# A change to a kernel

A Trainium2 kernel in raw Bass. Each change is traced through the code before it is run; then its result is given, and at the end why.

## The kernel

This version passes the check below. Parts that the changes do not touch are left out, as marked.

~~~python
import concourse.bass as bass
from concourse import mybir
from contextlib import ExitStack, contextmanager
F32 = mybir.dt.float32
F16 = mybir.dt.float16
BF16 = mybir.dt.bfloat16
FP8 = mybir.dt.float8e4
I32 = mybir.dt.int32
U8 = mybir.dt.uint8
ALU = mybir.AluOpType
ACT = mybir.ActivationFunctionType
X = mybir.AxisListType.X
P = 128
PARTS = 3
CH = 8
HOT = 56
# ... lines 17 to 27 left out
def wait_count(eng, s, sem, value):
    eng.wait_ge(sem, value)
    if not isinstance(value, int):
        eng.sem_inc(s["passed"], 1)
def carry_waits(nc, k, spare):
    nc.tensor.matmul(spare, k.zero[:, :], k.zero[:, 0:1], start=True, stop=True)
@contextmanager
def phase(nc, names, again=False):
    with ExitStack() as st:
        sems = {n: st.enter_context(nc.semaphore(n)) for n in names.split()}
        with nc.Block() as block:
            yield sems, block
        if again:
            zero(nc, sems)
def zero(nc, sems):
    numbers = [h.num for h in sems.values()]
# ... lines 44 to 53 left out
def each_row(eng, nb, row):
    row(0, 0, 1, True)
    with eng.Fori(0, (nb - 1) // 2) as i:
        row(i * 2 + 1, 1, i + 1, False)
        row(i * 2 + 2, 0, i + 2, False)
def make_plan(x, src, dst, nb_w, out, cap):
    k = Record()
    k.N, k.D = x.shape
    k.E = src.shape[0]
    k.L = nb_w.shape[0]
    k.NB = -(-k.N // P)
    assert k.NB % 2 == 1 and k.D == 64
    k.G = max(g for g in range(1, 8) if k.NB % g == 0)
    k.NG = k.NB // k.G
# ... lines 68 to 75 left out
def allocate(nc, k, st):
    def sb(name, shape, dt):
        return st.enter_context(nc.sbuf_tensor(name, shape, dt))
# ... lines 79 to 83 left out
    k.before = sb("before", [P, P], BF16)
# ... lines 85 to 90 left out
    k.cur = sb("cur", [P, k.NB * k.D], F32)
# ... lines 92 to 104 left out
def allocate_sort(nc, k, st):
    def sb(name, shape, dt):
        return st.enter_context(nc.sbuf_tensor(name, shape, dt))
# ... lines 108 to 117 left out
        def _(pool):
            nc.gpsimd.iota(k.iota[:, :], [[1, P]], base=0, channel_multiplier=0,
                           allow_small_or_imprecise_dtypes=True).then_inc(s["iota_done"], 1)
            nc.gpsimd.iota(k.pcol[:, :], [[0, 1]], base=0, channel_multiplier=1,
                           allow_small_or_imprecise_dtypes=True).then_inc(s["iota_done"], 1)
        @block.vector
        def _(dve):
            dve.wait_ge(s["iota_done"], 2)
            for t in (k.ident, k.ident16, k.identb):
                nc.vector.tensor_scalar(t[:, :], k.iota[:, :], k.pcol[:, 0:1], None, ALU.is_equal)
            nc.vector.tensor_scalar(k.before[:, :], k.iota[:, :], k.pcol[:, 0:1], None, ALU.is_lt)
            nc.vector.memset(k.ones[:, :], 1.0)
            nc.vector.memset(k.zero[:, :], 0.0).then_inc(s["made"], 1)
            dve.wait_ge(s["made"], 1)
def load_edges(nc, k, src, dst):
# ... lines 133 to 136 left out
    with phase(nc, "padded loaded step") as (s, block):
        @block.sync
        def _(sp):
            sp.wait_ge(s["padded"], 2)
            for e, t in ((src, k.srci), (dst, k.dsti)):
                for a, b in spans:
                    sp.dma_start(t[a:b, 0:k.NT],
                                 e[a * k.NT:b * k.NT].rearrange("(p t) -> p t", t=k.NT)).then_inc(s["loaded"], 16)
                if rest:
                    sp.dma_start(t[full:full + 1, 0:rest],
                                 e[full * k.NT:k.E].rearrange("(p t) -> p t", p=1)).then_inc(s["loaded"], 16)
        @block.vector
        def _(dve):
# ... lines 150 to 153 left out
            dve.wait_ge(s["loaded"], 16 * n_loads)
# ... lines 155 to 162 left out
def sort_edges(nc, k):
    NB, NPAIR = k.NB, k.NT // (2 * CH)
    with ExitStack() as st:
        def sb(name, shape, dt):
            return st.enter_context(nc.sbuf_tensor(name, shape, dt))
        def ps(name, shape, dt=F32):
            return st.enter_context(nc.psum_tensor(name, shape, dt))
# ... lines 170 to 187 left out
        with phase(nc, "passed init_a init_b staged rows transposed one_sT_ready counted count_ready ranked slots_ready "
# ... lines 189 to 234 left out
            def _(act):
                act.wait_ge(s["counted"], 1)
                nc.scalar.activation(count_sb[:, 0, :], count_ps[:, :], ACT.Copy).then_inc(s["count_ready"], 1)
                with act.Fori(0, NPAIR) as i:
                    for b in range(2):
                        act.wait_ge(s["transposed"], i * 2 + b + 1)
                        nc.scalar.activation(one_sT[:, :, :], one_sT_ps[:, :, :], ACT.Copy).then_inc(s["one_sT_ready"], 1)
                        for j in range(CH):
                            act.wait_ge(s["counted"], i * (2 * CH) + b * CH + j + 2)
                            nc.scalar.activation(count_sb[:, (j + 1) % 2, :], count_ps[:, :],
                                                 ACT.Copy).then_inc(s["count_ready"], 1)
# ... lines 246 to 297 left out
def normalise(k, s, step, rows, h, centred):
# ... lines 299 to 307 left out
    dve.tensor_scalar(k.var[:, :], k.var[:, :], 1.0 / k.D, EPS_LN, ALU.mult, ALU.add).then_inc(s["value_ready"], 1)
# ... lines 309 to 318 left out
def count_spills(nc, k):
    spans = [(a, min(a + 512, k.NT)) for a in range(0, k.NT, 512)]
    with ExitStack() as st:
        col_ps = [st.enter_context(nc.psum_tensor(f"col_ps{i}", [P, 512], F32)) for i in range(len(spans))]
        all_f = st.enter_context(nc.sbuf_tensor("all_f", [1, len(spans)], F32))
        with phase(nc, "summed step") as (s, block):
            @block.tensor
            def _(pe):
                for i, (a, z) in enumerate(spans):
                    last = nc.tensor.matmul(col_ps[i][:, 0:z - a], k.ones[:, :], k.spill[:, a:z], start=True, stop=True)
                last.then_inc(s["summed"], 1)
            @block.vector
            def _(dve):
                step = Chain(dve, s["step"])
                dve.wait_ge(s["summed"], 1)
                for i, (a, z) in enumerate(spans):
                    dve.tensor_copy(k.col_spills[:, a:z], col_ps[i][0:1, 0:z - a])
                    last = dve.tensor_reduce(all_f[:, i:i + 1], col_ps[i][0:1, 0:z - a], X, ALU.add)
                step(last)
                with nc.allow_low_precision("whole numbers"):
                    step(dve.tensor_reduce(k.some_spill[:, :], all_f[:, :], X, ALU.max))
def spilled_edges(nc, k, stored, gathers, by, acc, width, stage):
    NB, D = k.NB, k.D
# ... lines 342 to 344 left out
    with nc.If(spilled > 0):
        with spill_phase(nc, k) as (s, block):
            @block.sync
            def _(sp):
                for rows, table in stored:
                    sp.dma_start(table.rearrange("(b p) d -> p b d", p=P), nodes(k, rows)).then_inc(s["spill_stored"], 16)
                sp.wait_ge(s["spill_stored"], 16 * len(stored))
# ... lines 352 to 358 left out
def spilled_column(nc, k, t, gathers, by, acc, width, stage, group, n):
    NB, D = k.NB, k.D
    with ExitStack() as st:
        def sb(name, shape, dt):
            return st.enter_context(nc.sbuf_tensor(name + "_" + stage, shape, dt))
# ... lines 364 to 368 left out
        row = sb("sp_row", [P, 2, D], F32)
# ... lines 370 to 372 left out
        with spill_phase(nc, k) as (s, block):
            block.sync(idle)
            @block.gpsimd
            def _(pool):
                pool.wait_ge(s["picked"], 1)
                for i, (table, _e) in enumerate(gathers):
                    pool.indirect_dma_start(out=row[:, i, :], out_offset=None, in_=table,
                                            in_offset=bass.IndirectOffsetOnAxis(ap=index[:, i:i + 1], axis=0),
                                            bounds_check=NB * P - 1, oob_is_err=False).then_inc(s["gathered_rows"], 16)
            @block.tensor
            def _(pe):
                pe.wait_ge(s["placed"], 1)
                for i in range(n):
                    last = pe.matmul(total_ps[i][:, :, :], place[:, :], spread[:, i * group:(i + 1) * group, :],
                                     start=True, stop=True)
                last.then_inc(s["multiplied"], 1)
            @block.scalar
            def _(act):
                if stage == "masks":
                    act.wait_ge(s["multiplied"], 1)
                    act.activation(logit[:, :], logit[:, :], ACT.Sigmoid, bias=k.b3[:, 0:1]).then_inc(s["multiplied"], 1)
            @block.vector
            def _(dve):
# ... lines 396 to 407 left out
                summed = 1
                if stage == "masks":
                    step(dve.tensor_tensor(row[:, 0, :], row[:, 0, :], row[:, 1, :], ALU.add))
                    step(dve.scalar_tensor_tensor(row[:, 0, :], row[:, 0, :], 0.0, k.w3[:, :], ALU.max, ALU.mult))
                    dve.tensor_reduce(logit[:, :], row[:, 0, :], X, ALU.add).then_inc(s["multiplied"], 1)
# ... lines 413 to 417 left out
                    summed = 3
# ... lines 419 to 424 left out
                dve.sem_inc(s["placed"], 1)
                dve.wait_ge(s["multiplied"], summed)
# ... lines 427 to 430 left out
def first_table(nc, k, x):
    whole = k.N // P
    with phase(nc, "padded loaded value_ready root_ready step") as (s, block):
        @block.sync
        def _(sp):
            sp.wait_ge(s["padded"], 1)
            sp.dma_start(nodes(k, k.res)[:, 0:whole, :],
                         x[0:whole * P, :].rearrange("(b p) d -> p b d", p=P)).then_inc(s["loaded"], 16)
            if k.N > whole * P:
                sp.dma_start(nodes(k, k.res)[0:k.N - whole * P, whole, :], x[whole * P:k.N, :]).then_inc(s["loaded"], 16)
        block.scalar(sqrt_on_act(nc, k, s))
        @block.vector
        def _(dve):
            step = Chain(dve, s["step"])
            dve.memset(k.res[:, :], 0.0).then_inc(s["padded"], 1)
            dve.wait_ge(s["loaded"], 16 * (1 + (k.N > whole * P)))
            normalise(k, s, step, nodes(k, k.res), nodes(k, k.cur), nodes(k, k.one))
            split3(k, step, k.table_s, nodes(k, k.cur), nodes(k, k.one))
def build_and_sum(nc, k):
    NB, G, NG, D = k.NB, k.G, k.NG, k.D
    Q = NB * NG
    with ExitStack() as st:
        def sb(name, shape, dt):
            return st.enter_context(nc.sbuf_tensor(name, shape, dt))
        def ps(name, shape, dt=F32):
            return st.enter_context(nc.psum_tensor(name, shape, dt))
        places = sb("places", [P, NG, G * P, 2], BF16)
        hot = sb("hot", [P, NG, 3, G * P], U8)
        hot_d = sb("hot_d", [P, 2, G, P], U8)
        counts = sb("counts", [P, 2, G, P], BF16)
        rows = sb("rows", [P, 2, PARTS * D], BF16)
        src_ps = ps("src_ps", [P, 8, P])
        dst_ps = ps("dst_ps", [P, 8, P])
        cnt_ps = ps("cnt_ps", [P, 8, P])
        sum_ps = ps("sum_ps", [P, G, D])
        sems = " ".join([f"places_in{g} stored{g}" for g in range(NG)])
        with phase(nc, "passed hotT src_turned dst_turned hot_ready hot_d_ready counted counts_ready "
                       "rows_ready summed added step " + sems) as (s, block):
# ... lines 469 to 471 left out
            def _(pool):
                def row(r, b, nth, first):
                    for g in range(NG):
                        if not first:
                            wait_count(pool, s, s["hotT"], (r - 1) * NG + g + 1)
                        tile = k.slots_dram[bass.ds((r * NB + g * G) * P, G * P), :]
                        pool.dma_start(places[:, g, :, :], tile.rearrange("a b -> (a b)").partition_broadcast(P))\
                            .then_inc(places_in[g], 16)
                each_row(pool, NB, row)
            @block.sync
            def _(sp):
                def row(r, b, nth, first):
                    for g in range(NG):
                        q = r * NG + g
                        wait_count(sp, s, s["hotT"], q + 1)
                        wait_count(sp, s, s["hot_ready"], q + 1)
                        sp.dma_start(k.hot_dram[bass.ds(r, 1), :, g, :, :].rearrange("r p a b -> (r p) a b"),
                                     hot[:, g, :, :]).then_inc(stored[g], 16)
                each_row(sp, NB, row)
                for g in range(NG):
                    sp.wait_ge(stored[g], 16 * NB)
            @block.tensor
            def _(pe):
                def turn(r, g, first):
                    q = r * NG + g
                    pe.wait_ge(s["hotT"], q + 1)
                    if not (first and g == 0):
                        pe.wait_ge(s["hot_ready"], q)
                    carry_waits(nc, k, src_ps[:, 7, 0:1])
                    for j in range(G):
                        last = nc.tensor.matmul(src_ps[:, j, :], hot[:, g, 0, j * P:(j + 1) * P].bitcast(FP8), k.identb[:, :],
                                                start=True, stop=True)
                    last.then_inc(s["src_turned"], 1)
                    if not (first and g == 0):
                        pe.wait_ge(s["hot_d_ready"], q)
                    carry_waits(nc, k, dst_ps[:, 7, 0:1])
                    for j in range(G):
                        last = nc.tensor.matmul(dst_ps[:, j, :], hot[:, g, 1, j * P:(j + 1) * P].bitcast(FP8), k.identb[:, :],
                                                start=True, stop=True)
                    last.then_inc(s["dst_turned"], 1)
                def count(q, g, b):
                    pe.wait_ge(s["hot_ready"], q + 1)
                    pe.wait_ge(s["hot_d_ready"], q + 1)
                    carry_waits(nc, k, cnt_ps[:, 7, 0:1])
                    for j in range(G):
                        last = nc.tensor.matmul(cnt_ps[:, j, :], hot[:, g, 2, j * P:(j + 1) * P].bitcast(FP8),
                                                hot_d[:, (b + g) % 2, j, :].bitcast(FP8), start=True, stop=True)
                    last.then_inc(s["counted"], 1)
                def add_up(q, r, g, b):
                    pe.wait_ge(s["counts_ready"], q + 1)
                    pe.wait_ge(s["rows_ready"], r + 1)
                    pe.wait_ge(s["added"], q + 1)
                    for j in range(G):
                        for part in range(PARTS):
                            last = nc.tensor.matmul(sum_ps[:, j, :], counts[:, (b + g) % 2, j, :],
                                                    rows[:, b, part * D:(part + 1) * D],
                                                    start=part == 0, stop=part == PARTS - 1)
                    last.then_inc(s["summed"], 1)
                def row(r, b, nth, first):
                    for g in range(NG):
                        turn(r, g, first)
                        if g >= 2:
                            add_up(r * NG + g - 2, r, g - 2, b)
                        elif not first:
                            add_up(r * NG + g - 2, r - 1, NG + g - 2, 1 - b)
                        if g >= 1:
                            count(r * NG + g - 1, g - 1, b)
                        elif not first:
                            count(r * NG - 1, NG - 1, 1 - b)
                each_row(pe, NB, row)
                add_up(Q - 2, NB - 1, NG - 2, 0)
                count(Q - 1, NG - 1, 0)
                add_up(Q - 1, NB - 1, NG - 1, 0)
            @block.scalar
            def _(act):
                def take_counts(q, g, b):
                    act.wait_ge(s["counted"], q + 1)
                    nc.scalar.activation(counts[:, (b + g) % 2, :, :], cnt_ps[:, 0:G, :], ACT.Copy)\
                        .then_inc(s["counts_ready"], 1)
                def row(r, b, nth, first):
                    for g in range(NG):
                        act.wait_ge(s["src_turned"], r * NG + g + 1)
                        if not first:
                            act.wait_ge(stored[g], r * 16)
                        nc.scalar.activation(hot[:, g, 2, :].rearrange("p (j e) -> p j e", e=P), src_ps[:, 0:G, :],
                                             ACT.Copy, scale=float(HOT)).then_inc(s["hot_ready"], 1)
                        if g == 0:
                            nc.scalar.activation(rows[:, b, :],
                                                 k.table_s[:, bass.ds(r, 1), :, :].rearrange("p r a d -> p (r a d)"),
                                                 ACT.Copy).then_inc(s["rows_ready"], 1)
                        if g >= 1:
                            take_counts(r * NG + g - 1, g - 1, b)
                        elif not first:
                            take_counts(r * NG - 1, NG - 1, 1 - b)
                each_row(act, NB, row)
                take_counts(Q - 1, NG - 1, 0)
            @block.vector
            def _(dve):
                sums = nodes(k, k.one)
                dve.memset(k.one[:, :], 0.0).then_inc(s["added"], 1)
                dve.wait_ge(s["added"], 1)
                def take_dst(q, g, b):
                    dve.wait_ge(s["dst_turned"], q + 1)
                    dve.tensor_scalar(hot_d[:, (b + g) % 2, :, :], dst_ps[:, 0:G, :], float(HOT), None, ALU.mult)\
                        .then_inc(s["hot_d_ready"], 1)
                def add_in(q, g):
                    dve.wait_ge(s["summed"], q + 1)
                    dve.tensor_tensor(sums[:, g * G:(g + 1) * G, :], sums[:, g * G:(g + 1) * G, :], sum_ps[:, :, :],
                                      ALU.add).then_inc(s["added"], 1)
                def row(r, b, nth, first):
                    for g in range(NG):
                        dve.wait_ge(places_in[g], r * 16 + 16)
                        if not first:
                            dve.wait_ge(stored[g], r * 16)
                        for end in range(2):
                            last = dve.tensor_scalar(hot[:, g, end, :], places[:, g, :, end], k.pcol[:, 0:1], float(HOT),
# ... lines 588 to 591 left out
                        elif not first:
# ... lines 593 to 595 left out
                        elif not first:
                            add_in(r * NG + g - 3, NG + g - 3)
                each_row(dve, NB, row)
                take_dst(Q - 1, NG - 1, 0)
                for back in (3, 2, 1):
                    add_in(Q - back, NG - back)
                dve.wait_ge(s["added"], Q + 1)
def second_table(nc, k):
    with phase(nc, "value_ready root_ready step") as (s, block):
        block.scalar(sqrt_on_act(nc, k, s))
        @block.vector
        def _(dve):
            step = Chain(dve, s["step"])
            step(dve.tensor_tensor(k.res[:, :], k.res[:, :], k.one[:, :], ALU.add))
            normalise(k, s, step, nodes(k, k.res), nodes(k, k.cur), nodes(k, k.one))
            step(dve.tensor_tensor(k.res[:, :], k.res[:, :], k.cur[:, :], ALU.add))
def allocate_layers(nc, k, st):
    def sb(name, shape, dt):
        return st.enter_context(nc.sbuf_tensor(name, shape, dt))
# ... lines 615 to 622 left out
def node_products(nc, k, l, w):
    D, NB, BLK = k.D, k.NB, 4
    spans = [(a, min(a + BLK, NB)) for a in range(0, NB, BLK)]
    n = len(spans)
    with ExitStack() as st:
        def sb(name, shape, dt):
            return st.enter_context(nc.sbuf_tensor(name, shape, dt))
        def ps(name, shape, dt=F32):
            return st.enter_context(nc.psum_tensor(name, shape, dt))
# ... lines 632 to 634 left out
        turn_ps = [ps(f"turn_ps{i}", [D, BLK * P]) for i in range(2)]
        hid_ps = [ps(f"hid_ps{i}", [2 * D, BLK * P]) for i in range(2)]
        att_ps = [ps(f"att_ps{i}", [P, BLK, 2 * D]) for i in range(2)]
        with phase(nc, "cleared weights turned curT_ready hidden hid_ready attended taken step", again=True) as (s, block):
            @block.sync
            def _(sp):
                def col(a):
                    return a[bass.ds(l, 1), :].rearrange("o d -> d o")
                at = bass.ds(l, 1)
# ... lines 644 to 651 left out
                for dst, src in loads:
                    sp.dma_start(dst, src).then_inc(s["weights"], 16)
                sp.wait_ge(s["cleared"], 1)
                for h in range(2):
                    sp.dma_start(k.w2[h * D:(h + 1) * D, h * D:(h + 1) * D],
# ... lines 657 to 659 left out
            def _(pe):
                cur = nodes(k, k.cur)
                def turn(m):
# ... lines 663 to 665 left out
                    for blk in range(a, z):
                        last = nc.tensor.transpose(turn_ps[m % 2][:, (blk - a) * P:(blk - a + 1) * P],
                                                   cur[:, blk, :], k.ident[:, :])
# ... lines 669 to 676 left out
                def attend(m):
                    a, z = spans[m]
                    pe.wait_ge(s["hid_ready"], m + 1)
                    if m >= 2:
                        pe.wait_ge(s["taken"], m - 1)
# ... lines 682 to 694 left out
            def _(act):
# ... lines 696 to 703 left out
                for m in range(n + 1):
                    if m < n:
# ... lines 706 to 709 left out
                        nc.scalar.activation(curT[:, m % 2, 0:(z - a) * P], turn_ps[m % 2][:, 0:(z - a) * P],
                                             ACT.Copy).then_inc(s["curT_ready"], 1)
# ... lines 712 to 714 left out
            def _(dve):
# ... lines 716 to 718 left out
                for m, (a, z) in enumerate(spans):
                    dve.wait_ge(s["attended"], m + 1)
                    dve.tensor_copy(nodes(k, k.one)[:, a:z, :], att_ps[m % 2][:, 0:z - a, 0:D])
                    dve.tensor_tensor(nodes(k, k.two)[:, a:z, :], att_ps[m % 2][:, 0:z - a, D:2 * D],
                                      k.b2[:, :].unsqueeze(1).to_broadcast([P, z - a, D]), ALU.add).then_inc(s["taken"], 1)
                dve.wait_ge(s["taken"], n)
                split3(k, step, k.table_s, nodes(k, k.one), nodes(k, rest))
                split3(k, step, k.table_d, nodes(k, k.two), nodes(k, rest))
def edge_masks(nc, k):
    NB, G, NG, D = k.NB, k.G, k.NG, k.D
    MID = NG // 2
    with ExitStack() as st:
        def sb(name, shape, dt):
            return st.enter_context(nc.sbuf_tensor(name, shape, dt))
        def ps(name, shape, dt=F32):
            return st.enter_context(nc.psum_tensor(name, shape, dt))
        hot = sb("hot_a", [P, 2, NG, 3, G * P], U8)
        rows = sb("rows_a", [P, 2, PARTS * D], BF16)
        weighed = sb("weighed", [P, 2, G, D], F32)
# ... lines 738 to 740 left out
        parts = sb("parts", [P, NB, PARTS], BF16)
        pre_ps = [ps(f"pre_ps{i}", [P, 8, D]) for i in range(4)]
        total_ps = [ps(f"total_ps{i}", [P, PARTS + 1]) for i in range(2)]
        sems = " ".join([f"in{b}_{g}" for b in range(2) for g in range(NG)])
        with phase(nc, "passed rows_ready gathered weigh logits gated parts_ready summed taken step pool_step "
                       + sems, again=True) as (s, block):
            loaded = [[s[f"in{b}_{g}"] for g in range(NG)] for b in range(2)]
            @block.sync
            def _(sp):
                def row(r, b, nth, first):
                    for g in range(NG):
                        wait_count(sp, s, s["summed"], r + 1)
                        sp.dma_start(hot[:, b, g, :, :],
                                     k.hot_dram[bass.ds(r, 1), :, g, :, :].rearrange("r p a b -> (r p) a b"))\
                            .then_inc(loaded[b][g], 16)
                each_row(sp, NB, row)
            @block.tensor
            def _(pe):
                pe.sem_inc(s["summed"], 2)
                pe.sem_inc(s["gathered"], NG)
                def gather(q, r, g, b, nth):
                    pe.wait_ge(loaded[b][g], nth * 16)
# ... lines 763 to 765 left out
                    carry_waits(nc, k, pre_ps[g % 4][:, 7, 0:1])
                    for j in range(G):
                        d = (g * G + j)
                        for end in range(2):
                            for part in range(PARTS):
                                table = rows[:, b, part * D:(part + 1) * D] if end == 0 else k.table_d[:, d, part, :]
                                last = nc.tensor.matmul(pre_ps[g % 4][:, j, :], hot[:, b, g, end, j * P:(j + 1) * P].bitcast(FP8),
                                                        table, start=end + part == 0, stop=end == 1 and part == 2)
                    last.then_inc(s["gathered"], 1)
                def sum_masks(r, b):
                    pe.wait_ge(s["parts_ready"], r + 1)
                    pe.wait_ge(s["taken"], r + 1)
                    carry_waits(nc, k, total_ps[b][:, PARTS:PARTS + 1])
                    for g in range(NG):
                        for j in range(G):
                            t = g * G + j
                            last = nc.tensor.matmul(total_ps[b][:, 0:PARTS], hot[:, b, g, 2, j * P:(j + 1) * P].bitcast(FP8),
                                                    parts[:, t, :], start=t == 0, stop=t == NB - 1)
                    last.then_inc(s["summed"], 1)
                def row(r, b, nth, first):
                    for g in range(NG):
                        gather(r * NG + g, r, g, b, nth)
                        if g == MID and not first:
                            sum_masks(r - 1, 1 - b)
                each_row(pe, NB, row)
                sum_masks(NB - 1, 0)
            @block.scalar
            def _(act):
                def gates(r, b):
                    act.wait_ge(s["logits"], r * NG + NG)
                    nc.scalar.activation(gate[:, b, :], logit[:, b, :], ACT.Sigmoid, bias=k.b3[:, 0:1])\
                        .then_inc(s["gated"], 1)
                def row(r, b, nth, first):
                    if not first:
                        act.wait_ge(s["gathered"], r * NG)
                    nc.scalar.activation(rows[:, b, :],
                                         k.table_s[:, bass.ds(r, 1), :, :].rearrange("p r a d -> p (r a d)"),
                                         ACT.Copy).then_inc(s["rows_ready"], 1)
                    if not first:
                        gates(r - 1, 1 - b)
                each_row(act, NB, row)
                gates(NB - 1, 0)
            @block.gpsimd
            def _(pool):
                def row(r, b, nth, first):
# ... lines 811 to 813 left out
                    step(pool.tensor_scalar(fresh[:, :], gate[:, b, :], ZETA - GAMMA, GAMMA, ALU.mult, ALU.add))
                    step(pool.tensor_scalar(fresh[:, :], fresh[:, :], 0.0, 1.0, ALU.max, ALU.min))
                    pool.tensor_copy(k.mask[:, bass.ds(r * NB, NB)], fresh[:, :])
                    step(pool.tensor_copy(parts[:, :, 0], fresh[:, :]))
                    step(pool.tensor_tensor(fresh[:, :], fresh[:, :], parts[:, :, 0], ALU.subtract))
                    step(pool.tensor_copy(parts[:, :, 1], fresh[:, :]))
                    step(pool.tensor_tensor(fresh[:, :], fresh[:, :], parts[:, :, 1], ALU.subtract))
                    step(pool.tensor_copy(parts[:, :, 2], fresh[:, :]))
                    pool.sem_inc(s["parts_ready"], 1)
                each_row(pool, NB, row)
            @block.vector
            def _(dve):
                dve.sem_inc(s["weigh"], 3)
                dve.sem_inc(s["taken"], 2)
                def reduce(q, g, b):
                    dve.wait_ge(s["weigh"], q + 4)
                    dve.tensor_reduce(logit[:, b, g * G:(g + 1) * G], weighed[:, (b + g) % 2, :, :], X, ALU.add)\
                        .then_inc(s["logits"], 1)
                def take(r, b):
                    dve.wait_ge(s["summed"], r + 3)
                    dve.tensor_reduce(k.sums[:, bass.ds(r, 1)], total_ps[b][:, 0:PARTS], X, ALU.add).then_inc(s["taken"], 1)
                def row(r, b, nth, first):
                    for g in range(NG):
                        q = r * NG + g
                        if not (first and g < 2):
                            dve.wait_ge(s["logits"], q - 1)
                        dve.wait_ge(s["gathered"], q + NG + 1)
                        dve.scalar_tensor_tensor(weighed[:, (b + g) % 2, :, :], pre_ps[g % 4][:, 0:G, :], 0.0,
                                                 k.w3[:, :].unsqueeze(1).to_broadcast([P, G, D]),
                                                 ALU.max, ALU.mult).then_inc(s["weigh"], 1)
                        if g >= 1:
                            reduce(q - 1, g - 1, b)
                        elif not first:
                            reduce(q - 1, NG - 1, 1 - b)
                    if not first:
                        take(r - 1, 1 - b)
                each_row(dve, NB, row)
                reduce(NB * NG - 1, NG - 1, 0)
                take(NB - 1, 0)
                dve.wait_ge(s["taken"], NB + 2)
def scale_rows(nc, k):
    with phase(nc, "value_ready root_ready step", again=True) as (s, block):
        block.scalar(sqrt_on_act(nc, k, s))
        @block.vector
        def _(dve):
            step = Chain(dve, s["step"])
            dve.tensor_scalar(k.var[:, :], k.sums[:, :], EPS_SUM, None, ALU.add).then_inc(s["value_ready"], 1)
            inverse_root(s, step, k.var[:, :], k.root[:, :], k.inv[:, :], k.mean[:, :])
            step(dve.tensor_scalar(k.inv[:, :], k.inv[:, :], 0.0, D_MAX, ALU.max, ALU.min))
            step(dve.tensor_tensor(nodes(k, k.one), nodes(k, k.cur),
                                   k.inv[:, :].unsqueeze(2).to_broadcast([P, k.NB, k.D]), ALU.mult))
            split3(k, step, k.table_d, nodes(k, k.one), nodes(k, k.two))
# ... lines 866 to 959 stand in the diff
        def _(dve):
            step = Chain(dve, s["step"])
            step(dve.tensor_tensor(nodes(k, k.cur), nodes(k, k.cur),
                                   k.inv[:, :].unsqueeze(2).to_broadcast([P, k.NB, k.D]), ALU.mult))
            step(dve.tensor_tensor(k.res[:, :], k.res[:, :], k.cur[:, :], ALU.add))
def store(nc, k, out):
    whole = k.N // P
    with phase(nc, "stored") as (s, block):
        @block.sync
        def _(sp):
            sp.dma_start(out[0:whole * P, :].rearrange("(b p) d -> p b d", p=P),
                         nodes(k, k.res)[:, 0:whole, :]).then_inc(s["stored"], 16)
            if k.N > whole * P:
                sp.dma_start(out[whole * P:k.N, :], nodes(k, k.res)[0:k.N - whole * P, whole, :]).then_inc(s["stored"], 16)
            sp.wait_ge(s["stored"], 16 * (1 + (k.N > whole * P)))
def gnn(nc, x, src, dst, nb_w, nb_b, self_w, self_b, att1_w, att1_b, att2_w, att2_b, out, cap=P):
    k = make_plan(x, src, dst, nb_w, out, cap)
    w = Record()
    w.nb_w, w.nb_b, w.self_w, w.self_b = nb_w, nb_b, self_w, self_b
    w.att1_w, w.att1_b, w.att2_w, w.att2_b = att1_w, att1_b, att2_w, att2_b
    k.slots_dram = nc.dram_tensor("slots_scratch", [k.SLOTS, 2], BF16).ap()
    k.hot_dram = nc.dram_tensor("hot_scratch", [k.NB, P, k.NG, 3, k.G * P], U8).ap()
    k.rows_a_dram = nc.dram_tensor("rows_a_scratch", [k.NB * P, k.D], F32).ap()
    k.rows_b_dram = nc.dram_tensor("rows_b_scratch", [k.NB * P, k.D], F32).ap()
    with ExitStack() as st:
        allocate(nc, k, st)
        with ExitStack() as sort_st:
            allocate_sort(nc, k, sort_st)
            constants(nc, k)
            load_edges(nc, k, src, dst)
            sort_edges(nc, k)
        count_spills(nc, k)
        first_table(nc, k, x)
        build_and_sum(nc, k)
        spilled_edges(nc, k, [(k.cur, k.rows_a_dram)], [(k.rows_a_dram, k.srci)], k.dsti, nodes(k, k.one), k.D, "hop")
        second_table(nc, k)
        allocate_layers(nc, k, st)
        with nc.Fori(0, k.L) as l:
            node_products(nc, k, l, w)
            edge_masks(nc, k)
            spilled_edges(nc, k, [(k.one, k.rows_a_dram), (k.two, k.rows_b_dram)],
                          [(k.rows_a_dram, k.srci), (k.rows_b_dram, k.dsti)], k.srci,
                          k.sums[:, :].unsqueeze(2), 1, "masks")
            scale_rows(nc, k)
            sum_messages(nc, k)
            spilled_edges(nc, k, [(k.one, k.rows_a_dram)], [(k.rows_a_dram, k.dsti)], k.srci, nodes(k, k.cur), k.D, "messages")
            end_layer(nc, k)
        store(nc, k, out)
_INS = ["x", "src", "dst", "L1_gnn_nb_W", "L1_gnn_nb_b", "L1_gnn_self_W", "L1_gnn_self_b",
        "L1_gnn_att1_W", "L1_gnn_att1_b", "L1_gnn_att2_W", "L1_gnn_att2_b"]
# ... lines 1010 to 1025 left out
~~~

## The check

Each version is built for the chip and then run in the instruction-level simulator with its race detector on. The run must end, and the outputs must be finite and agree with the reference within bounds. A version can fail by a data race, a semaphore race, a deadlock, NaN or inf, wrong values, a read of memory that it has not written, or a refusal by the build. The simulator fills memory that was never written with NaN and refuses most reads of bytes that still belong to an earlier tile.

## Change 1, to the kernel above

~~~diff
--- before.py
+++ after.py
@@ -866,94 +866,124 @@
 def sum_messages(nc, k):
     NB, G, NG, D = k.NB, k.G, k.NG, k.D
     Q = NB * NG
+    LATE = min(4, NG - 1)
     with ExitStack() as st:
         def sb(name, shape, dt):
             return st.enter_context(nc.sbuf_tensor(name, shape, dt))
         def ps(name, shape, dt=F32):
             return st.enter_context(nc.psum_tensor(name, shape, dt))
-        hot = sb("hot_b", [P, NG, 2, G * P], U8)
-        hot_f = sb("hot_f", [P, 2, G, P], F32)
-        message = sb("message", [P, 2, G, D], F32)
+        hot = sb("hot_b", [P, 2, NG, 2, G * P], U8)
+        message = sb("message", [P, NG, G, D], F32)
+        parts = sb("message_parts", [P, NG, G, PARTS, D], BF16)
         row_ps = [ps(f"row_ps{i}", [P, 8, D]) for i in range(4)]
-        sum_ps = [ps(f"sum_ps{i}", [P, D]) for i in range(2)]
-        sems = " ".join([f"in{g}" for g in range(NG)])
-        with phase(nc, "passed gathered scaled widened added summed taken " + sems, again=True) as (s, block):
-            loaded = [s[f"in{g}"] for g in range(NG)]
+        sum_ps = [ps(f"sum_ps{i}", [P, PARTS * D]) for i in range(2)]
+        sems = " ".join([f"in{b}_{g}" for b in range(2) for g in range(NG)])
+        with phase(nc, "gathered scaled first_ready rest_ready second_ready third_ready added taken "
+                       + sems, again=True) as (s, block):
+            loaded = [[s[f"in{b}_{g}"] for g in range(NG)] for b in range(2)]
+            def late(r, g, b, by, first, do):
+                if g >= by:
+                    do(r * NG + g - by, r, g - by, b)
+                elif not first:
+                    do(r * NG + g - by, r - 1, NG + g - by, 1 - b)
             @block.sync
             def _(sp):
                 def row(r, b, nth, first):
                     for g in range(NG):
                         if not first:
-                            wait_count(sp, s, s["gathered"], (r - 1) * NG + g + 1)
-                            wait_count(sp, s, s["widened"], (r - 1) * NG + g + 1)
-                        sp.dma_start(hot[:, g, :, :],
+                            sp.wait_ge(s["added"], (r - 1) * NG + g + 1)
+                        sp.dma_start(hot[:, b, g, :, :],
                                      k.hot_dram[bass.ds(r, 1), :, g, 1:3, :].rearrange("r p a b -> (r p) a b"))\
-                            .then_inc(loaded[g], 16)
+                            .then_inc(loaded[b][g], 16)
                 each_row(sp, NB, row)
             @block.tensor
             def _(pe):
-                def gather(q, r, g):
-                    pe.wait_ge(loaded[g], r * 16 + 16)
+                pe.sem_inc(s["added"], NG)
+                def gather(q, r, g, b, nth):
+                    pe.wait_ge(loaded[b][g], nth * 16)
                     pe.wait_ge(s["scaled"], q + 1)
                     carry_waits(nc, k, row_ps[g % 4][:, 7, 0:1])
                     for j in range(G):
                         for part in range(PARTS):
-                            last = nc.tensor.matmul(row_ps[g % 4][:, j, :], hot[:, g, 0, j * P:(j + 1) * P].bitcast(FP8),
+                            last = nc.tensor.matmul(row_ps[g % 4][:, j, :],
+                                                    hot[:, b, g, 0, j * P:(j + 1) * P].bitcast(FP8),
                                                     k.table_d[:, g * G + j, part, :],
                                                     start=part == 0, stop=part == PARTS - 1)
                     last.then_inc(s["gathered"], 1)
                 def add_up(q, r, g, b):
-                    pe.wait_ge(s["scaled"], q + 4)
-                    pe.wait_ge(s["widened"], q + 1)
+                    pe.wait_ge(s["third_ready"], q + 1)
                     if g == 0:
                         pe.wait_ge(s["taken"], r + 1)
+                    carry_waits(nc, k, row_ps[(g + LATE) % 4][:, 7, 0:1])
                     for j in range(G):
                         t = g * G + j
-                        last = nc.tensor.matmul(sum_ps[b][:, :], hot_f[:, (b + g) % 2, j, :],
-                                                message[:, (b + g) % 2, j, :], start=t == 0, stop=t == NB - 1)
+                        last = nc.tensor.matmul(sum_ps[b][:, :],
+                                                hot[:, b, g, 1, j * P:(j + 1) * P].bitcast(FP8),
+                                                parts[:, g, j, :, :].rearrange("p c d -> p (c d)"),
+                                                start=t == 0, stop=t == NB - 1)
                     last.then_inc(s["added"], 1)
                 def row(r, b, nth, first):
                     for g in range(NG):
-                        gather(r * NG + g, r, g)
-                        if g >= 2:
-                            add_up(r * NG + g - 2, r, g - 2, b)
-                        elif not first:
-                            add_up(r * NG + g - 2, r - 1, NG + g - 2, 1 - b)
+                        gather(r * NG + g, r, g, b, nth)
+                        late(r, g, b, LATE, first, add_up)
                 each_row(pe, NB, row)
-                add_up(Q - 2, NB - 1, NG - 2, 0)
-                add_up(Q - 1, NB - 1, NG - 1, 0)
+                for back in range(LATE, 0, -1):
+                    add_up(Q - back, NB - 1, NG - back, 0)
             @block.scalar
             def _(act):
-                act.sem_inc(s["taken"], 2)
-                def take(r, b):
-                    act.wait_ge(s["added"], r * NG + NG)
-                    nc.scalar.activation(k.cur[:, bass.ds(r * D, D)], sum_ps[b][:, :], ACT.Copy).then_inc(s["taken"], 1)
-                def row(r, b, nth, first):
-                    for g in range(NG):
-                        act.wait_ge(loaded[g], r * 16 + 16)
-                        if not (first and g < 2):
-                            act.wait_ge(s["added"], r * NG + g - 1)
-                        nc.scalar.activation(hot_f[:, (b + g) % 2, :, :],
-                                             hot[:, g, 1, :].rearrange("p (j e) -> p j e", e=P), ACT.Copy, scale=1.0 / HOT)\
-                            .then_inc(s["widened"], 1)
-                        if g == 2 and not first:
-                            take(r - 1, 1 - b)
+                def second(q, r, g, b):
+                    act.wait_ge(s["rest_ready"], q + 1)
+                    nc.scalar.activation(parts[:, g, :, 1, :], message[:, g, :, :], ACT.Copy)\
+                        .then_inc(s["second_ready"], 1)
+                def row(r, b, nth, first):
+                    for g in range(NG):
+                        q = r * NG + g
+                        act.wait_ge(s["scaled"], q + 5)
+                        if not first:
+                            act.wait_ge(s["added"], q + 1)
+                        nc.scalar.activation(parts[:, g, :, 0, :], message[:, g, :, :], ACT.Copy)\
+                            .then_inc(s["first_ready"], 1)
+                        late(r, g, b, 1, first, second)
                 each_row(act, NB, row)
-                take(NB - 1, 0)
-                act.wait_ge(s["taken"], NB + 2)
+                second(Q - 1, NB - 1, NG - 1, 0)
+            @block.gpsimd
+            def _(pool):
+                def row(r, b, nth, first):
+                    for g in range(NG):
+                        pool.wait_ge(s["first_ready"], r * NG + g + 1)
+                        pool.tensor_tensor(message[:, g, :, :], message[:, g, :, :], parts[:, g, :, 0, :],
+                                           ALU.subtract).then_inc(s["rest_ready"], 1)
+                each_row(pool, NB, row)
             @block.vector
             def _(dve):
-                dve.sem_inc(s["scaled"], 3)
+                dve.sem_inc(s["scaled"], 4)
+                dve.sem_inc(s["taken"], 2)
+                def third(q, r, g, b):
+                    dve.wait_ge(s["second_ready"], q + 1)
+                    dve.tensor_tensor(parts[:, g, :, 2, :], message[:, g, :, :], parts[:, g, :, 1, :],
+                                      ALU.subtract).then_inc(s["third_ready"], 1)
+                def take(r, b):
+                    dve.wait_ge(s["added"], (r + 1) * NG + NG)
+                    dve.tensor_reduce(k.cur[:, bass.ds(r * D, D)],
+                                      sum_ps[b][:, :].rearrange("p (c d) -> p d c", d=D), X, ALU.add)\
+                        .then_inc(s["taken"], 1)
                 def row(r, b, nth, first):
                     for g in range(NG):
                         q = r * NG + g
                         dve.wait_ge(s["gathered"], q + 1)
-                        if not (first and g < 2):
-                            dve.wait_ge(s["added"], q - 1)
-                        dve.tensor_tensor(message[:, (b + g) % 2, :, :], row_ps[g % 4][:, 0:G, :],
+                        if not first:
+                            dve.wait_ge(s["third_ready"], q - NG + 1)
+                        dve.tensor_tensor(message[:, g, :, :], row_ps[g % 4][:, 0:G, :],
                                           k.mask[:, bass.ds(r * NB + g * G, G)].unsqueeze(2).to_broadcast([P, G, D]),
                                           ALU.mult).then_inc(s["scaled"], 1)
+                        late(r, g, b, 2, first, third)
+                        if g == min(5, NG - 1) and not first:
+                            take(r - 1, 1 - b)
                 each_row(dve, NB, row)
+                third(Q - 2, NB - 1, NG - 2, 0)
+                third(Q - 1, NB - 1, NG - 1, 0)
+                take(NB - 1, 0)
+                dve.wait_ge(s["taken"], NB + 2)
 def end_layer(nc, k):
     with phase(nc, "step", again=True) as (s, block):
         @block.vector
~~~

### Trace

1. Hunks, in order.
- `LATE = min(4, NG - 1)`: lag of `add_up`.
- Buffers: `hot` gains a row-parity axis; `hot_f` goes; `message` is one slot per g; `parts` is new, [P, NG, G, 3, D] BF16; `sum_ps` widens to 192 fp32.
- Semaphores: `passed`, `widened` and `summed` go; `first_ready rest_ready second_ready third_ready` come; `in{b}_{g}`.
- SP: waits on `added`, loads `hot[:, b, g]`.
- PE: `added` primed by NG; `gather` waits `scaled >= q+1`; `add_up` waits `third_ready`, calls `carry_waits` into `row_ps[(g + LATE) % 4][:, 7, 0:1]`, multiplies FP8 by BF16.
- ACT: writes parts 0 and 1; `take` leaves.
- Pool: new block, in-place subtract on `message`.
- DVE: `scaled` primed 4 (was 3), `taken` primed 2, `third`, `take` as a reduce.

2. Shapes. The input sizes and the lines setting D and L are not printed; D = 64, NB odd, G ≤ 7, NG = NB/G odd. The passing tail `for back in (3, 2, 1): add_in(Q - back, NG - back)` needs NG ≥ 3. The trace runs NG = 5 or more (LATE = 4) and notes NG = 3 (LATE = 2). PSUM: four `row_ps` of 8×64×4 = 2048 bytes, one bank each; two `sum_ps` of 768 bytes. The matmul output is 192 columns, under 512. SBUF growth per partition is NB×(512 + 256 + 384) = 1152·NB bytes against 256·NB + 1536·G before; the total cannot be formed.

3. Does `row_ps` stay protected for `gather`? With priming 4, `scaled >= q+1` means DVE scale q-4 is done. Inside a row, bank g%4 was last filled by q-4: closed. Across rows with NG = 5: gather q=5 is g=0, bank 0. The previous gather, q=4 (g=4), also used bank 0. Gather 5 waits `scaled >= 6`, which is scales 0 and 1 only. Scale 4 reads `row_ps[0][:, 0:G, :]`. The old code had priming 3 and, between gather 4 and gather 5, `add_up(q-2)` waiting `scaled >= q+4`, that is scale 2; that would not cover scale 4, so the passing version excludes NG = 5 (NG ≡ 1 mod 4). For NG ≡ 3 mod 4, say NG = 7: banks run 0,1,2,3,0,1,2 then 0,1,2. Gather at g=0 (q=7) reuses bank 0 last filled by g=4 (q=4), a distance of 3. The old priming of 3 gave scale q-3 done, matching exactly. For NG = 3 the banks run 0,1,2,0,1,2, again distance 3.

4. Does the new priming of 4 leave that distance uncovered? With NG = 7, gather 7 waits `scaled >= 8`, so scales 0..3. Scale 4 is needed. Other PE waits before gather 7: after gather 6 comes `add_up(2)`, waiting `third_ready >= 3`. DVE issues `third(2)` via `late(r, g, b, 2, ...)` at g=4, right after scale 4. The Trainium skill, "PSUM — Partial Sum Buffer", states that the VectorE queue is strict FIFO, and third(2) follows scale 4 in it. So `add_up(q')` is tied to the DVE stream past scale q'+2, and gather q follows `add_up(q-5)`, past scale q-3. Distance 3 is reached, though only by queue order: the increment belongs to `third`, not to the scale. A semaphore chain on scale 4 itself: third(2) waits `second_ready >= 3`; ACT issues second(2) after first(3), which waits `scaled >= 8`, scale 3. That chain stops one short, so this case rests on DVE order. For NG = 3, LATE = 2, gather q follows `add_up(q-3)`, past scale q-1.

5. The new `carry_waits` in `add_up`. It is a matmul with `start=True` writing `row_ps[(g + LATE) % 4][:, 7, 0:1]`. First call, NG = 7: gather 4 (bank 0) ends with `then_inc(s["gathered"], 1)`, then `add_up(0)` has g=0, bank (0+4)%4 = 0. It waits `third_ready >= 1`, which is third(0), issued after scale 2. DVE meanwhile passes `gathered >= 5` and reads `row_ps[0][:, 0:G, :]` in scale 4. Is the PE write ordered with that read? Scale 4 waits on `gathered >= 5` and, after the first row, `third_ready`; neither follows the carry matmul. The carry waits on third(0), which precedes scale 4. Neither order is fixed. The bytes differ (slot 7 starts at byte 1792; G ≤ 7 reads up to byte 1791), but the bank is the same and all 128 partitions are involved. The Trainium skill, "PSUM — Partial Sum Buffer", states that a TensorE write and a VectorE read on one bank and quadrant collide even at disjoint columns. In `gather`, by contrast, the carry comes before the `gathered` increment, so it is ordered with the DVE read that waits for that increment. Here it lands in the bank just handed to DVE.

6. The same for other trips. Middle, NG = 7, row 1, g=5: gather bank 1, `add_up` with g=1, carry bank (1+4)%4 = 1, the bank scale 12 reads. Row boundary, g=0 (q=7): `add_up(3)` with g=3, bank 3, last read by scale 3, which is behind third(3): ordered. Tail: `add_up(Q-4)`, g=3, bank 3: ordered; these are past their scales. For NG = 3: gather 2 fills bank 2, `add_up(0)` carries into bank (0+2)%4 = 2 after third(0), which DVE issues after scale 2; that case is ordered by DVE queue order. So the conflict appears for NG ≥ 7 on every g ≥ 4. The expression `min(5, NG - 1)` and `pre_ps[g % 4]` point to NG above 4, but the value is not printed. Data is not harmed: the group in that bank is finished, and `start=True` clears bits only.

7. `hot` reload. SP row r waits `added >= (r-1)·NG+g+1`; less the priming NG, add_up of row r-2, group g is done, and gather of that group precedes it on PE. Row 1 needs `added >= g+1`, met by priming, slot b=1 fresh. `loaded[b][g] >= nth·16`: r=0 gives 16, r=1 gives 16, r=2 gives 32. Consistent.

8. `message` and `parts` chain. ACT first(q) waits `scaled >= q+5` (scale q) and `added >= q+1` (add_up q-NG released `parts[:, g]`). Pool waits `first_ready`; second waits `rest_ready`; third waits `second_ready`; the next scale on slot g waits `third_ready >= q-NG+1`. Each link has its own increment. All three parts are written before `add_up` reads them. Pool operands are SBUF only.

9. `take`. It waits `added >= (r+1)·NG+NG`, all of row r. With NG = 7, take(r-1) sits at g=5; the last add_up of row r-1 is issued at g=3 and needs third from g=1: no cycle. `add_up` at g=0 of row r waits `taken >= r+1`, take(r-2), done in row r-1. The final wait NB+2 matches 2 + NB increments.

10. Values. Three BF16 parts sum to the fp32 message; `hot[..., 1, ...]` bytes of 56 read as FP8 match the old `1.0 / HOT` scaling if 56 encodes 1.0 (0x38 in e4m3 does).

11. Weighing. Counts, values and liveness close. The unordered carry matmul of step 5 into the bank DVE is reading comes first, at gather 4 of row 0, for NG ≥ 7; the queue-order dependence of step 4 is second. Both are data races. The forecast is a PSUM bank conflict, with a pass left open if NG = 3 or if only overlapping bytes are compared.

Verdict before the run: it fails with a data race (chance of passing: 35 in 100).

### Result

The version failed with a data race.

~~~text
PsumBankConflict: PSUM bank conflict (core 0): DVE READ(row_ps0) and the earlier PE WRITE(row_ps0) both use PSUM bank 0, partitions 0-31, and nothing orders them: the earlier instruction is PE instruction #39133 and engine DVE is only synchronized with PE instructions through #39132.
Prior Instruction I-5424 :  PE Matmult wait:S[taken]>=1 out=[dt.float32@row_ps0_set+448:[[512, 128], [1, 1]]] in=[dt.bfloat16@zero_set:[[128, 128], [1, 1]], dt.bfloat16@zero_set:[[128, 128], [1, 128]]] start_tensor_calc=True stop_tensor_calc=True tile_size=(128, 128) tile_position=(0, 0) 
Current Instruction I-6332 : DVE TensorTensor wait:S[gathered]>=5 out=[dt.float32@message_set+1792:[[3136, 128], [1, 448]]] in=[dt.float32@row_ps0_set:[[512, 128], [1, 448]], dt.float32@mask_set+28:[[2401, 128], [1, 7], [0, 64]]] op=AluOpType.mult  update:S[scaled]++1
~~~

## Trying a fix

Step 5 found it: PE #39133 is the carry of `add_up(0)`, and the DVE TensorTensor waiting `gathered>=5` is scale 4, in bank 0. Step 6 misses carries at the next row's g = 1 to 3. Repair: a bank whose scale precedes `third(q)`, `(g + 2) % 4`.

~~~diff
--- before.py
+++ after.py
@@ -915,5 +915,5 @@
                     if g == 0:
                         pe.wait_ge(s["taken"], r + 1)
-                    carry_waits(nc, k, row_ps[(g + LATE) % 4][:, 7, 0:1])
+                    carry_waits(nc, k, row_ps[(g + 2) % 4][:, 7, 0:1])
                     for j in range(G):
                         t = g * G + j
~~~

With NG = 7, `third_ready >= q+1` puts scale q+2 behind the carry. Only the two latest gathers' banks may still be read; for g = 0 to 6 the carry now takes banks 2, 3, 0, 1, 2, 3, 0, each clear of them, tail included. No count or buffer changes. The proof leans on DVE completing in order, as step 4 does. A hidden second fault, perhaps the register waits on SP without `passed`, is the remaining risk. Chance of passing: 80 in 100.

The patched version passed the check.

The run confirms that moving the carry to `row_ps[(g + 2) % 4]` clears the conflict at NG = 7, and the register waits without `passed` proved no second fault in this check; the patched version was not run on a chip. It cures the fault: each carry follows its bank's last reader and precedes the next hand-over. It gives up nothing of the change. The try's "each clear of them, tail included" is false for the tail: the carries of `add_up(Q - 4)` and `add_up(Q - 3)` go into banks 1 and 2, the banks of the two latest gathers, Q - 2 and Q - 1. They are ordered because DVE issues scales Q - 2 and Q - 1 before `third(Q - 4)` and `third(Q - 3)`. The other carry in `sum_messages`, in `gather`, needs no change.

## Why change 1 failed

The deciding rule is in the Trainium skill, "PSUM — Partial Sum Buffer": two engines that access one bank and quadrant at the same time collide even at disjoint columns, so the spare column protects nothing. Before the change `add_up` had no carry, and the carry in `gather` came before the `gathered` increment, so DVE's wait covered it. By the same page, a chip would raise `PSUM_COLLISION` and the reader could get wrong data when the accesses overlap (not run).

The trace in hindsight. Step 5 decided it and named the exact pair. The trace left NG open, because the input sizes are not printed; the message settles it at 7, through 448 columns (G = 7) and a mask row of 2401 (NB = 49), and shows that banks, not bytes, are compared. Step 2 is false in saying that the lines setting D and L are not printed: `k.N, k.D = x.shape` and `k.L = nb_w.shape[0]` stand in `make_plan`. Nothing in the verdict rests on it.

Step 6 is false in "Data is not harmed": on a chip a colliding reader can get wrong data. Its count of the conflicts, "on every g ≥ 4", is also too small. From row 1 on, its missed carries at g = 1, 2, 3 go into banks 0, 1, 2, which scales 7, 8, 9 of row 1 read unordered.

Step 11 says "Both are data races", which is false of the second in this check. The patched version keeps the step 4 dependence (priming 4, `scaled >= q + 1`), its own carry rests on the same DVE order, and the check accepts both. That settles nothing about the chip.

To carry over. When a dummy matmul is added to carry waits, work out its PSUM bank for each trip, across row boundaries too. Check that the write comes after the bank's last reader and before the increment that hands the bank to the next one; a spare column in the same bank is not enough.
